# A change to a kernel

A Trainium2 kernel in raw Bass. Each change is traced through the code before it is run; then its result is given, and at the end why.

## The inputs

From the reference program:

~~~python
kernel_name = 'mk_decoder_preln_d1_seqx_r4_0ad0e3'
~~~

The reference program's inputs, by name, type and shape:

~~~text
x: float32 [8, 512, 256]
ctx_512: float32 [8, 512, 128]
L0_attn_W_qkv: float32 [768, 256]
L0_attn_b_qkv: float32 [768]
L0_attn_W_out: float32 [256, 256]
L0_attn_b_out: float32 [256]
L0_xattn_Wk: float32 [256, 256]
L0_xattn_bk: float32 [256]
L0_xattn_Wq: float32 [256, 256]
L0_xattn_bq: float32 [256]
L0_xattn_Wv: float32 [256, 256]
L0_xattn_bv: float32 [256]
L0_xattn_Wck: float32 [128, 256]
L0_xattn_bck: float32 [256]
L0_xattn_Wcq: float32 [256, 256]
L0_xattn_bcq: float32 [256]
L0_xattn_Wcv: float32 [128, 256]
L0_xattn_bcv: float32 [256]
L0_xattn_Wp: float32 [256, 256]
L0_xattn_bp: float32 [256]
L0_ffn_Wg: float32 [256, 16]
L0_ffn_w1: float32 [16, 256, 1024]
L0_ffn_w2: float32 [16, 1024, 256]
~~~

## The kernel

This version passes the check below. Parts that the changes do not touch are left out, as marked.

~~~python
from contextlib import ExitStack
import numpy as np
import concourse.bass as bass
from concourse import mybir
F32 = mybir.dt.float32
F16 = mybir.dt.float16
BF16 = mybir.dt.bfloat16
U32 = mybir.dt.uint32
ALU = mybir.AluOpType
ACT = mybir.ActivationFunctionType
AX_X = mybir.AxisListType.X
P = 128
NB, T, D, DC = 8, 512, 256, 128
H, HD = 16, 16
TT = T // P
FT = D // P
GH = 4
NG = H // GH
SLOTS = NG * TT * 2
S_UNITS = H * TT
RING_S = RING_K = 3
LEAD = 12
E, CAP, F = 16, NB * T // 16, 1024
FF = F // P
STACK = 96
MROWS = STACK + 2
WSCALE = 16.0
MSCALE = 1024.0
SM_SCALE = HD ** -0.5
P_RING = 4
NO_ROW = 65536
NEG = -1e30
LN_EPS = 1e-5
def q_from(kind, kt):
    return kt * P if kind == "B" else 0
class Body:
    def __init__(self, kind, prev, nxt, nx2, n, dn=0, route=False):
        self.kind, self.prev, self.nxt, self.nx2, self.route = kind, prev, nxt, nx2, route
        self.parity = n % 2
        self.fin = prev if prev in ("A", "C") else None
        self.attn_slot = 12 if kind else 7
        self.ln_slot = 5 if nx2 == "B" else 3
        self.n, self.dn = n, dn
        self.base, self.stride, self.i = {}, {}, 0
    def at(self, sem, k=0):
        return self.base[sem] + self.i * self.stride.get(sem, 0) + k if self.stride.get(sem, 0) \
            else self.base[sem] + k
    def batch(self, ahead=0):
        n = self.n + ahead
        if n < NB:
            return n + self.dn * self.i if self.dn else n
        b = (n - NB) // 2
        return b + (self.dn // 2) * self.i if self.dn else b
    def counts(self):
        c, run, prep, had = {}, self.kind is not None, self.nxt, self.prev is not None
        c["scores_q"] = c["max_done"] = (2 * (SLOTS - LEAD) if run else 0) + (2 * LEAD if prep else 0)
        groups = (3 if run else 0) + (1 if prep else 0)
# ... lines 58 to 74 left out
        c["ln_step"] = 3 * (ln + rt)
        c["x_bias"] = ln
        c["xT_out"] = c["xT_lo"] = 2 * ln
        c["ctx_in"] = 16 * int(self.nx2 == "C")
# ... lines 79 to 82 left out
        c["swap_in_0"] = c["swap_in_1"] = 16 * rope
        c["hi_out"] = c["lo_out"] = 4 if self.nx2 else 0
        c["parts_stored"] = 64 if self.nx2 else 0
        c["stack_in"] = 128 if prep else 0
# ... lines 87 to 95 left out
    def av(self, t):
        kind = self.kind if t >= 3 else self.prev
        if not kind:
            return None
        half = (t + 1) % 2
        unit = (t - 3 - half) % SLOTS
        first = q_from(kind, unit % 8 // 2)
        q0, q1 = max(first, half * T // 2), (half + 1) * T // 2
        return (t < 3, unit, q0, q1, q0 == first) if q0 < q1 else None
    def av_count(self, t):
        return sum(self.av(i) is not None for i in range(t + 1))
    def jobs(self):
        out = []
        if self.nxt:
            out += [(2, "v", 0), (4, "v", 1), (29, "negmax", 0)]
        if self.kind:
            out += [(5, "negmax", 1), (13, "negmax", 2), (21, "negmax", 3)]
        if self.nx2 == "A":
            out += [(7, "xT", 0), (8, "xT", 1)]
            out += [({-2: 9, -1: 17}[self.n] + 2 * j if self.n < 0 else 10 + 5 * j, "proj", j) for j in range(4)]
        if self.nx2 == "B":
            out += [(10, "xT", 0), (11, "xT", 1), (14, "proj", 0), (16, "proj", 1), (18, "proj", 2), (20, "proj", 3)]
        if self.nx2 == "C":
            out += [(7, "ctxT", 0), (9, "proj", 0), (11, "proj", 1), (14, "proj", 2), (17, "proj", 3)]
        if self.fin:
            out += [(23 + (self.nx2 == "B"), "out", 0), (27, "out", 1)] if self.kind else [(8, "out", 0), (9, "out", 1)]
        if self.route:
            out += [(19, "zT", 0), (20, "zT", 1), (22, "logits", 0), (25, "count", 0)]
        return sorted(out, key=lambda j: j[0])
    def freed(self, idx):
        if idx < 0:
            return ("rope_in" if self.n < 0 else "negmax_rows" if self.kind else "route_dve"), 0
        _, name, j = self.jobs()[idx]
        if name == "proj":
            return ("rope_in" if self.nx2 == "A" else "lo_out"), j + 1
        if name == "negmax":
            return "negmax_rows", (j if j else 4) if self.kind else 1
        return {"xT": ("xT_lo", j + 1), "ctxT": ("ctxT_lo", 1), "zT": ("zT_out", j + 1), "v": ("v_out", 2 * j + 2),
                "out": ("x_out", j + 1), "logits": ("route_dve", 2),
                "count": ("route_dve", 12)}[name]
ROUTE_STEPS = 18
# ... lines 137 to 164 left out
def stretches(eng, blocks):
    for times, bodies in blocks:
        if times == 1:
            for b in bodies:
                yield b
        else:
            with eng.Fori(0, times) as i:
                for b in bodies:
                    b.i = i
                    yield b
                    b.i = 0
def need(eng, sem, value):
    if not isinstance(value, int) or value > 0:
        eng.wait_ge(sem, value)
def build(nc, a):
    blocks, total = plan()
    ctx = ExitStack()
    with ctx:
        def sb(name, shape, dt):
            return ctx.enter_context(nc.sbuf_tensor(name, shape, dt))
        def sem(name):
            return ctx.enter_context(nc.semaphore(name))
        parts_dram = nc.dram_tensor("parts_scratch", [2, 2, 2, D, T], F16).ap()
        recip_dram = nc.dram_tensor("recip_scratch", [H, T], F32).ap()
        rows_dram = nc.dram_tensor("rows_scratch", [E * CAP, D], F32).ap()
        back_dram = nc.dram_tensor("back_scratch", [E * CAP, D + 2], F32).ap()
        psS = ctx.enter_context(nc.psum_tensor("psS", [P, RING_S, T], F32))
        psK = ctx.enter_context(nc.psum_tensor("psK", [P, RING_K, T], F32))
        psO = ctx.enter_context(nc.psum_tensor("psO", [P, T], F32))
        psM = ctx.enter_context(nc.psum_tensor("psM", [P, T], F32))
        X = sb("X", [P, NB, TT * D], F32)
        stack = sb("stack", [P, 2, 2, H * T], F16)
        probs = sb("probs", [P, P_RING, 2, T], F32)
        V = sb("V", [P, 2, TT, H * 2 * HD], F32)
        parts = sb("parts", [P, 2, FT, 2, T], F16)
        xn = sb("xn", [P, TT, D], F32)
        xT = sb("xT", [P, 2, FT, T], F16)
        U = sb("U", [P, 2, T], F32)
# ... lines 203 to 275 left out
        x0_in, x1_in, x_in, w_in, wqkv_in, bias_in, cst_in, w_hi, w_lo = (
            sem(n) for n in ("x0_in", "x1_in", "x_in", "w_in", "wqkv_in", "bias_in", "cst_in", "w_hi", "w_lo"))
        rows_zero, stack_set0, stack_set1, cst_set, v_ones, misc_set = (
            sem(n) for n in ("rows_zero", "stack_set0", "stack_set1", "cst_set", "v_ones", "misc_set"))
# ... lines 280 to 285 left out
        def s_unit(b, t, j):
            u = 2 * (t + LEAD) + j
            later = u >= S_UNITS
            return later, u % S_UNITS, 2 * t + j if b.kind else 2 * t + j - 2 * (SLOTS - LEAD)
        def has_s(b, later):
            return b.nxt if later else b.kind
        products = ((0, 0), (0, 1), (1, 0))
        def product(out, left, right, ks):
            steps = [(k, x, y) for k in ks for x, y in products]
            for k, x, y in steps:
                mm = nc.tensor.matmul(out, left(x, k), right(y, k), start=(k, x, y) == steps[0], stop=(k, x, y) == steps[-1])
            return mm
        def stack_of(parity, q_or_k):
            return stack[:, parity, q_or_k, :].rearrange("p (h t) -> p h t", h=H)
        def v_of(parity):
            return V[:, parity, :, :].rearrange("p k (h c) -> p k h c", h=H)
        def evacuated(b, t):
            if t == 2 and b.prev:
                return NG - 1
            return t // 8 - 1 if b.kind and t > 2 and t % 8 == 2 else None
        def expert_hi(act, e, c, loaded, which):
            src, dst, came, used, out = ((w1_sb[c], w1_parts[c], ew1_in[c], (hid_done, e * 4 - 4), w1_hi),
                                         (w2_sb[c], w2_parts[c], ew2_in[c], (y_done, e - 1), w2_hi))[which]
            act.wait_ge(came, loaded)
            need(act, *used)
            for k in range(2):
                n = src.shape[1] // 2
                o = nc.scalar.mul(dst[:, 0, n * k:n * (k + 1), :], src[:, n * k:n * (k + 1), :], WSCALE)
            o.then_inc(out, 1)
        block = ctx.enter_context(nc.Block())
        @block.sync
        def _(sp):
# ... lines 318 to 320 left out
            for j, src in enumerate((a["L0_attn_b_out"], a["L0_xattn_bp"])):
                sp.dma_start(bias_o[:, j, :], src.rearrange("(o n) -> o n", o=1).to_broadcast([P, D])).then_inc(bias_in, 16)
            for j, src in enumerate((a["L0_attn_b_qkv"][2 * D:3 * D], a["L0_xattn_bv"], a["L0_xattn_bcv"])):
                sp.dma_start(bias_v[:, j, :], src.rearrange("(o n) -> o n", o=1).to_broadcast([P, D])).then_inc(bias_in, 16)
            sp.dma_start(X[:, 1, :].rearrange("p (t d) -> p t d", t=TT),
                         a["x"][1].rearrange("(t p) d -> p t d", p=P)).then_inc(x1_in, 16)
            def load_rest():
                for n in range(2, NB):
                    sp.dma_start(X[:, n, :].rearrange("p (t d) -> p t d", t=TT),
                                 a["x"][n].rearrange("(t p) d -> p t d", p=P)).then_inc(x_in, 16)
            def load_weights():
                sp.dma_start(raw_o, a["W_out_T"].rearrange("(k p) n -> p k n", p=P)).then_inc(w_in, 16)
                for j, name in enumerate(("L0_xattn_Wq", "L0_xattn_Wk", "L0_xattn_Wv", "L0_xattn_Wcq")):
                    sp.dma_start(raw_x[:, j, :, :], a[name].rearrange("(k p) n -> p k n", p=P)).then_inc(w_in, 16)
                sp.dma_start(raw_c[:, 0, :], a["L0_xattn_Wck"]).then_inc(w_in, 16)
                sp.dma_start(raw_c[:, 1, :], a["L0_xattn_Wcv"]).then_inc(w_in, 16)
                sp.dma_start(raw_p, a["L0_xattn_Wp"].rearrange("(k p) n -> p k n", p=P)).then_inc(w_in, 16)
                sp.dma_start(wg[:, :, :], a["L0_ffn_Wg"].rearrange("(k p) n -> p k n", p=P)).then_inc(w_in, 16)
            for b in stretches(sp, blocks):
                np_ = 1 - b.parity
                jobs = b.jobs()
                for t in range(SLOTS):
# ... lines 343 to 348 left out
                    if b.n == 7 and t % 8 == 6:
                        sp.dma_start(rows_dram.rearrange("(j p r) d -> j p (r d)", j=NG, p=32)[t // 8],
                                     stack[64:96, 0, :, :].rearrange("p a n -> p (a n)").bitcast(F32)).then_inc(rows_zero, 16)
                        sp.dma_start(back_dram.rearrange("(j p r) d -> j p (r d)", j=NG, p=32)[t // 8, :, 0:8192],
                                     stack[64:96, 0, :, :].rearrange("p a n -> p (a n)").bitcast(F32)).then_inc(rows_zero, 16)
                        sp.dma_start(back_dram.rearrange("(j p r) d -> j p (r d)", j=NG, p=32)[t // 8, :, 8192:],
                                     stack[64:96, 0, 0, 0:128].bitcast(F32)).then_inc(rows_zero, 16)
                    if b.route and t == 14:
                        need(sp, s["x_out"], b.at("x_out", 2 if b.fin else 0))
# ... lines 358 to 360 left out
                    if t == 0 and b.nx2 == "C":
                        need(sp, s["ctxT_out"], b.at("ctxT_out"))
                        if b.n == 7:
                            sp.wait_ge(s["lo_out"], b.at("lo_out"))
                        sp.dma_start(ctx_sb, a["ctx"][bass.ds(b.batch(2), 1)].rearrange("o (t p) c -> p (o t) c", p=P)
                                     ).then_inc(s["ctx_in"], 16)
# ... lines 367 to 373 left out
                        for i in range(GH):
                            h = GH * g + i
                            sp.dma_start(packed[HD * (h % 8):HD * (h % 8 + 1), h // 8, :],
                                         U[32 * i:32 * i + HD, g % 2, :]).then_inc(s[f"packed_{g % 2}"], 16)
                            sp.dma_start(sums[8 * h:8 * h + 8, :],
                                         U[32 * i + HD:32 * i + HD + 1, g % 2, :]).then_inc(s[f"packed_{g % 2}"], 16)
                    if t == 5 and b.prev:
                        sp.wait_ge(s["recip_done"], b.at("recip_done", 1))
                        sp.dma_start(recip_dram.rearrange("h (c t) -> (h c) t", c=8), recip[:, :]).then_inc(s["recip_stored"], 16)
                        sp.wait_ge(s["recip_stored"], b.at("recip_stored", 16))
                        for ft in range(FT):
                            sp.dma_start(recipB[:, ft, :],
                                         recip_dram.rearrange("(f h o) t -> f h o t", f=FT, o=1)[ft].to_broadcast([8, HD, T])
                                         ).then_inc(s["recip_in"], 16)
                    if b.nxt and t == 2:
                        sp.wait_ge((stack_set0, stack_set1)[np_], 2)
                        sp.wait_ge(s["parts_stored"], b.at("parts_stored"))
                        for qk, slots in ((0, (0, 0, 1, 1)), (1, (0, 1, 0, 1))):
                            for j, part in enumerate(slots):
                                sp.dma_start(stack_of(np_, qk)[HD * j:HD * (j + 1), :, :],
                                             parts_dram[np_, qk, part].rearrange("(h d) t -> d h t", d=HD)
                                             ).then_inc(s["stack_in"], 16)
                    for slot, name, j in jobs:
                        if name != "proj":
                            continue
                        ft, qk = j // 2, j % 2
                        if b.nx2 == "A" and t == slot:
                            if b.n < 0:
                                need(sp, s["lo_out"], b.at("lo_out", j - 1))
                            sp.wait_ge(s["rope_in"], b.at("rope_in", j + 1))
                            for o in range(2):
                                sp.dma_start(rope_s[o::2, j % 2, :], rope_x[1 - o::2, j % 2, :]).then_inc(s[f"swap_in_{j % 2}"], 16)
                        if t == slot + (6 if b.nx2 == "A" else 1):
                            sp.wait_ge(s["lo_out"], b.at("lo_out", j + 1))
                            sp.dma_start(parts_dram[b.parity, qk, :, ft * P:(ft + 1) * P, :].rearrange("s p t -> p s t"),
                                         parts[:, qk, ft, :, :]).then_inc(s["parts_stored"], 16)
# ... lines 410 to 414 left out
            def load_rows(e, c):
                sp.dma_start(rows_sb[c], rows_dram[bass.ds(e * CAP, CAP), :].rearrange("(s p) m -> p s m", p=P)
                             ).then_inc(rows_in[c], 16)
# ... lines 418 to 433 left out
        def _(pe):
            pe.wait_ge(cst_in, 16)
            pe.wait_ge(wqkv_in, 16 * 8)
            for b in stretches(pe, blocks):
                np_ = 1 - b.parity
                if b.n == -1:
                    pe.wait_ge(cst_set, 6)
# ... lines 441 to 444 left out
                for t in range(SLOTS):
                    av = b.av(t)
                    if av:
                        prev, unit, q0, q1, first = av
                        par = np_ if prev else b.parity
                        g, kt = unit // 8, unit % 8 // 2
                        if first:
# ... lines 452 to 454 left out
                            if kt == 0:
                                need(pe, s["av_out"], b.at("av_out", int(b.prev is not None) + g))
                        for i in range(GH):
                            mm = nc.tensor.matmul(psO[32 * i:32 * i + 32, q0:q1], v_of(par)[:, kt, GH * g + i, :],
                                                  probs[:, (unit + i // 2) % P_RING, i % 2, q0:q1],
                                                  start=kt == 0 and q0 == 0, stop=kt == TT - 1, skip_group_check=True)
                        mm.then_inc(s["av_done"], 1)
                    def maxima(j):
                        later, u, k = s_unit(b, t, j)
                        kind = has_s(b, later)
                        if not kind:
                            return
                        par = np_ if later else b.parity
                        h, qt = u // TT, u % TT
                        if later and u == 0:
                            pe.wait_ge(s["stack_in"], b.at("stack_in", 128))
                        if u == 0 or u >= RING_S:
                            need(pe, s["max_done"], b.at("max_done", k - (RING_S - 1 if u else 0)))
                        n = (qt + 1) * P if kind == "B" else T
                        out = psS[:, u % RING_S, 0:n]
                        mm = nc.tensor.matmul(out, stack_of(par, 0)[0:STACK, h, qt * P:(qt + 1) * P],
                                              stack_of(par, 1)[0:STACK, h, 0:n], start=True, stop=kind != "B",
                                              skip_group_check=kind == "B")
                        if kind == "B":
                            mm = nc.tensor.matmul(psS[:, u % RING_S, n - P:n], ident_bf, mask_q, start=False, stop=True,
                                                  skip_group_check=True)
                        mm.then_inc(s["scores_q"], 1)
                    def exponents(i):
                        if not b.kind:
                            return
                        g, kt, w = t // 8, t % 8 // 2, 2 * t + i
# ... lines 486 to 503 left out
                    for idx, (slot, name, j) in enumerate(jobs):
# ... lines 505 to 507 left out
                        need(pe, s[freed[0]], b.at(*freed))
                        if name == "xT" or name == "zT":
                            route = name == "zT"
                            ln_no = int(b.nx2 in ("A", "B")) + 1 if route else 1
# ... lines 512 to 514 left out
                        elif name == "ctxT":
                            pe.wait_ge(s["ctx_in"], b.at("ctx_in", 16))
                            for tt in range(TT):
                                mm = nc.tensor.transpose(psM[:, tt * P:(tt + 1) * P], ctx_sb[:, tt, :], ident)
                        elif name == "proj":
                            ft, qk = j // 2, j % 2
                            if j == 0 and b.nx2 != "C":
# ... lines 522 to 529 left out
                                def w(x, k):
                                    if b.nx2 == "A":
                                        return wqkv[:, x, k, qk * D + ft * P:qk * D + (ft + 1) * P]
                                    return wx[:, 3 if b.nx2 == "C" else qk, x, k, ft * P:(ft + 1) * P]
# ... lines 534 to 576 left out
            def transpose_rows(c, loaded, free):
                pe.wait_ge(rows_in[c], loaded)
                need(pe, rows_lo, free)
                for m in range(FT):
                    for st in range(2):
                        mm = nc.tensor.transpose(psR[c][:, m * CAP + st * P:m * CAP + (st + 1) * P],
                                                 rows_sb[c][:, st, m * P:(m + 1) * P], ident)
                mm.then_inc(rowsT_done, 1)
            def hidden(e, c):
                pe.wait_ge(w1_lo, e + 1)
                pe.wait_ge(rows_lo, e + 1)
                for f2 in range(FF // 2):
                    need(pe, hid_lo, e * 4 + f2 - 3)
                    for i in range(2):
                        f = 2 * f2 + i
                        mm = product(psH[f2][:, i * CAP:(i + 1) * CAP], lambda x, k: w1_parts[c][:, x, k, f * P:(f + 1) * P],
                                     lambda y, k: rowsT[c][:, y, k, :], range(FT))
                    mm.then_inc(hid_done, 1)
            def output(e, c, free):
                pe.wait_ge(w2_lo, e + 1)
                pe.wait_ge(hid_lo, e * 4 + 4)
                need(pe, y_out, free)
                for st in range(2):
                    mm = product(psY[c][:, st * D:(st + 1) * D], lambda x, f: hT[c][:, x, f, st * P:(st + 1) * P],
                                 lambda y, f: w2_parts[c][:, y, f, :], range(FF))
                mm.then_inc(y_done, 1)
# ... lines 603 to 622 left out
        def _(act):
            act.dma_start(consts[:, :], a["consts"]).then_inc(cst_in, 16)
            act.dma_start(rope_cs, a["rope"].rearrange("s p t -> p s t")).then_inc(wqkv_in, 16)
            for j, name in enumerate(("A_bq", "A_bk", "L0_xattn_bq", "L0_xattn_bk", "L0_xattn_bcq", "L0_xattn_bck")):
                src = a["L0_attn_b_qkv"][D * j:D * (j + 1)] if j < 2 else a[name]
                with nc.allow_non_contiguous_dma("a bias per feature, once"):
                    act.dma_start(bias_qk[:, j, :], src.rearrange("(f p) -> p f", p=P)).then_inc(wqkv_in, 16)
            act.wait_ge(wqkv_in, 16 * 8)
            nc.scalar.mul(to_split[0][0][0], to_split[0][0][1], WSCALE).then_inc(w_hi, 1)
            for b in stretches(act, blocks):
                np_ = 1 - b.parity
                if b.n == 0:
                    act.wait_ge(w_lo, 5)
                jobs = b.jobs()
                for t in range(SLOTS):
                    if b.n == -1 and t == 16:
                        act.wait_ge(w_in, 16 * 9)
                        for dst, src in to_split[1][0:4]:
                            nc.scalar.mul(dst, src, WSCALE).then_inc(w_hi, 1)
                    if b.fin and t == b.attn_slot:
                        act.wait_ge(*((s["attn_mul"], b.at("attn_mul", 1)) if b.fin == "A" else
                                      (s["attn_sum"], b.at("attn_sum", 1))))
                        need(act, s["x_out"], b.at("x_out"))
                        nc.scalar.copy(attn[:, 0, :, :], recipB[:, :, :]).then_inc(s["attn_hi"], 1)
                    if b.n == 24 and t == 3:
                        act.wait_ge(s["av_done"], total["av_done"])
                        act.wait_ge(s["x_stored"], b.at("x_stored"))
                        act.wait_ge(s["back_set"], b.at("back_set"))
                        for c in range(2):
                            for which in range(2):
                                expert_hi(act, c, c, 16, which)
# ... lines 654 to 673 left out
                    for idx, (slot, name, j) in enumerate(jobs):
                        if slot == t and name in ("xT", "zT", "ctxT", "proj", "negmax"):
                            act.wait_ge(s["jobs_done"], b.at("jobs_done", idx + 1))
                            if name == "xT":
                                need(act, s["v_out"], b.at("v_out"))
                                nc.scalar.copy(xT[:, 0, j, :], psM[:, :]).then_inc(s["xT_out"], 1)
                            elif name == "zT":
                                nc.scalar.copy(zT[:, j, :], psM[:, :]).then_inc(s["zT_out"], 1)
                            elif name == "ctxT":
                                nc.scalar.copy(ctxT[:, 0, :], psM[:, :]).then_inc(s["ctxT_out"], 1)
                            elif name == "proj":
                                ft, qk = j // 2, j % 2
                                bias = bias_qk[:, 2 * "ABC".index(b.nx2) + qk, ft:ft + 1]
# ... lines 687 to 695 left out
                            else:
# ... lines 697 to 704 left out
                                act.wait_ge(s["negmax_rows"], b.at("negmax_rows", k))
                                par = b.parity if j else np_
                                for part in range(2):
                                    act.dma_start(stack_of(par, 0)[STACK + part:STACK + part + 1, GH * g:GH * (g + 1), :],
                                                  mrows[GH * part:GH * (part + 1), :]).then_inc(s[f"negmax_in_{g % 2}"], 16)
                        if name == "proj" and b.nx2 == "A" and t == slot + 5:
                            act.wait_ge(s["rope_out"], b.at("rope_out", j + 1))
                            if j == 0:
# ... lines 713 to 717 left out
            def rows_high(e, c):
                act.wait_ge(rowsT_done, e + 1)
                need(act, hid_done, e * 4 - 4)
                nc.scalar.copy(rowsT[c][:, 0, :, :], psR[c].rearrange("p (m s) -> p m s", m=FT)).then_inc(rows_hi, 1)
            def relu_high(e, c, f2):
                act.wait_ge(hid_done, e * 4 + f2 + 1)
                if f2 == 0:
                    need(act, y_done, e - 1)
                nc.scalar.activation(hT[c][:, 0, 2 * f2:2 * f2 + 2, :], psH[f2].rearrange("p (f s) -> p f s", f=2), ACT.Relu
                                     ).then_inc(hid_hi, 1)
            def step(e, c, loaded, ahead=True):
                relu_high(e, c, 0)
                if ahead:
                    expert_hi(act, e + 1, 1 - c, loaded, 0)
                for f2 in range(1, 4):
                    relu_high(e, c, f2)
                if ahead:
                    rows_high(e + 1, 1 - c)
                    expert_hi(act, e + 1, 1 - c, loaded, 1)
            rows_high(0, 0)
            rows_high(1, 1)
            for f2 in range(4):
                relu_high(0, 0, f2)
            step(1, 1, 32)
            with act.Fori(0, E // 2 - 2) as i:
                step(i * 2 + 2, 0, i * 16 + 32)
                step(i * 2 + 3, 1, i * 16 + 48)
            step(E - 2, 0, 16 * (E // 2))
            step(E - 1, 1, 0, ahead=False)
        @block.vector
        def _(dve):
            nc.vector.memset(minus_half[:, :], -0.5).then_inc(misc_set, 1)
            nc.vector.memset(gate_scale[:, :], WSCALE ** -2)
            nc.vector.memset(filled[:, :], 0.0).then_inc(misc_set, 1)
            def set_stack(par, done):
                rows = stack[64:96, par, :, :].rearrange("p a n -> p (a n)").bitcast(F32)
                nc.vector.memset(rows, 0.0).then_inc(done, 1)
                pair = float(np.array([MSCALE, MSCALE], np.float16).view(np.float32)[0])
                nc.vector.memset(stack[96:98, par, 1, :].bitcast(F32), pair).then_inc(done, 1)
            def expert_lo(e, c, which):
                src, dst, hi, out = ((w1_sb[c], w1_parts[c], w1_hi, w1_lo), (w2_sb[c], w2_parts[c], w2_hi, w2_lo))[which]
                dve.wait_ge(hi, e + 1)
                nc.vector.scalar_tensor_tensor(out=dst[:, 1, :, :], in0=src, scalar=WSCALE, in1=dst[:, 0, :, :],
                                               op0=ALU.mult, op1=ALU.subtract).then_inc(out, 1)
            def split_low(high, low, k):
                dve.wait_ge(w_hi, k)
                nc.vector.scalar_tensor_tensor(out=low[0], in0=low[1], scalar=WSCALE, in1=high[0],
                                               op0=ALU.mult, op1=ALU.subtract).then_inc(w_lo, 1)
            def layernorm(b, batch, t, first, k):
                if t in (first, first + 1):
                    for tt in range(2 * (t - first), 2 * (t - first) + 2):
                        o = nc.vector.bn_stats(stats[:, tt, :], X[:, bass.ds(batch, 1), tt * D:(tt + 1) * D].rearrange("p o d -> p (o d)"))
                if t == first + 1:
                    o.then_inc(s["bn_done"], 1)
# ... lines 772 to 794 left out
            for b in stretches(dve, blocks):
                np_ = 1 - b.parity
                jobs = b.jobs()
                ln = int(b.nx2 in ("A", "B"))
                for t in range(SLOTS):
                    if b.nx2 == "B" and t == b.ln_slot:
                        need(dve, s["x_out"], b.at("x_out"))
                    if b.route and t == 12:
# ... lines 803 to 815 left out
                    if (b.kind and t in (4, 12, 20)) or (b.nxt and t == 28):
                        g = (t // 8 + 1) % NG
                        k = t // 8 + 1 if b.kind else 1
                        done = 2 * (t - 4) + 8 if b.kind else 16
                        view = negmax[:, g % 2, :].rearrange("p (h q) -> p q h", h=GH)
                        dve.wait_ge(s["max_done"], b.at("max_done", done))
                        need(dve, s["negmax_rows"], b.at("negmax_rows", k - 1))
                        nc.vector.tensor_scalar(mparts[:, :, 0, :], view, 1.0 / MSCALE, None, ALU.mult
                                                ).then_inc(s["negmax_hi"], 1)
                        dve.wait_ge(s["negmax_hi"], b.at("negmax_hi", k))
                        nc.vector.scalar_tensor_tensor(out=mparts[:, :, 1, :], in0=view, scalar=1.0 / MSCALE,
                                                       in1=mparts[:, :, 0, :], op0=ALU.mult, op1=ALU.subtract
                                                       ).then_inc(s["negmax_split"], 1)
                    if t == 5 and b.prev:
                        dve.wait_ge(s["packed_0"], b.at("packed_0"))
                        dve.wait_ge(s["packed_1"], b.at("packed_1", 128))
                        need(dve, s["recip_stored"], b.at("recip_stored"))
                        nc.vector.reciprocal(recip[:, :], sums[:, :]).then_inc(s["recip_done"], 1)
                    if b.n == 24 and t == 5:
                        for c in range(2):
                            for which in range(2):
                                expert_lo(c, c, which)
                    if ln and t in range(b.ln_slot, b.ln_slot + 4):
                        if b.nx2 == "A" and t == 3:
                            if b.n < 0:
                                dve.wait_ge(*((x0_in, 16) if b.n == -2 else (x1_in, 16)))
                            elif b.n == 0:
                                dve.wait_ge(x_in, 16 * (NB - 2))
                        layernorm(b, b.batch(2), t, b.ln_slot, 1)
                    if b.n == -2 and t == 7:
                        split_low(*to_split[0], 1)
                        dve.wait_ge(cst_in, 16)
                        nc.vector.tensor_copy(ident_bf, ident).then_inc(cst_set, 1)
                        nc.vector.tensor_copy(ident_h[:, :], ident).then_inc(cst_set, 1)
                        for j, dst in ((1, mask_q), (2, mask_k), (3, tri)):
                            nc.vector.tensor_copy(dst, consts[:, j * P:(j + 1) * P]).then_inc(cst_set, 1)
                        nc.vector.memset(ones_bf[:, :], 1.0).then_inc(cst_set, 1)
                        set_stack(0, stack_set0)
                    if b.n == -1 and t == 16:
                        nc.vector.tensor_scalar(bias_qk[:, 2:6, :], bias_qk[:, 2:6, :], WSCALE, None, ALU.mult)
                        for o in range(4):
                            split_low(to_split[1][o], to_split[1][4 + o], o + 2)
                    if b.n == -1 and t == 0:
                        dve.wait_ge(wqkv_in, 16 * 8)
                        dve.wait_ge(bias_in, 16 * 5)
                    if b.n == -2 and t == 25:
                        nc.vector.memset(V[:, :, :, :].rearrange("p a k (h c) -> p (a k) h c", h=H)[:, :, :, HD:2 * HD], 1.0
                                         ).then_inc(v_ones, 1)
                    if b.n == -1 and t == 9:
                        set_stack(1, stack_set1)
                    for idx, (slot, name, j) in enumerate(jobs):
                        if slot != t:
                            continue
                        done = b.at("jobs_done", idx + 1)
                        if name == "proj" and b.nx2 != "A":
                            ft, qk = j // 2, j % 2
                            dve.wait_ge(s["hi_out"], b.at("hi_out", j + 1))
                            nc.vector.scalar_tensor_tensor(
                                out=parts[:, qk, ft, 1, :], in0=psM[:, :],
                                scalar=bias_qk[:, 2 * "ABC".index(b.nx2) + qk, ft:ft + 1], in1=parts[:, qk, ft, 0, :],
                                op0=ALU.add, op1=ALU.subtract).then_inc(s["lo_out"], 1)
                        elif name == "xT":
                            dve.wait_ge(s["xT_out"], b.at("xT_out", j + 1))
                            nc.vector.tensor_tensor(xT[:, 1, j, :], psM[:, :], xT[:, 0, j, :], ALU.subtract).then_inc(s["xT_lo"], 1)
                        elif name == "ctxT":
                            dve.wait_ge(s["ctxT_out"], b.at("ctxT_out", 1))
                            nc.vector.tensor_tensor(ctxT[:, 1, :], psM[:, :], ctxT[:, 0, :], ALU.subtract).then_inc(s["ctxT_lo"], 1)
                        elif name == "v":
                            dve.wait_ge(s["jobs_done"], done)
                            for i in range(2):
                                tt = 2 * j + i
                                nc.vector.scalar_tensor_tensor(
                                    out=v_of(np_)[:, tt, :, 0:HD],
                                    in0=psM[:, i * D:(i + 1) * D].rearrange("p (h c) -> p h c", h=H), scalar=1.0 / WSCALE,
                                    in1=bias_v[:, "ABC".index(b.nxt), :].rearrange("p (h c) -> p h c", h=H),
                                    op0=ALU.mult, op1=ALU.add).then_inc(s["v_out"], 1)
                        elif name == "out":
                            dve.wait_ge(s["jobs_done"], done)
                            need(dve, s["x_bias"], b.at("x_bias", 0))
                            xs = X[:, bass.ds(b.batch(-1), 1), 2 * j * D:2 * (j + 1) * D].rearrange("p o d -> p (o d)")
                            nc.vector.scalar_tensor_tensor(out=xs, in0=psM[:, :], scalar=1.0 / WSCALE, in1=xs,
                                                           op0=ALU.mult, op1=ALU.add).then_inc(s["x_out"], 1)
                    for slot, name, j in jobs:
                        if name == "proj" and b.nx2 == "A" and t == slot + 4:
                            dve.wait_ge(s["rope_sin"], b.at("rope_sin", j + 1))
                            nc.vector.tensor_tensor(rope_s[:, j % 2, :], rope_s[:, j % 2, :], rope_c[:, j % 2, :], ALU.add).then_inc(s["rope_out"], 1)
                    if b.route:
                        layernorm(b, b.batch(-1) if b.kind is None else b.batch(-2), t, 12, ln + 1)
                        step = [2 * 0]
                        def chain(ins, k):
                            ins.then_inc(s["route_dve"], 1)
                            dve.wait_ge(s["route_dve"], b.at("route_dve", k))
                        def wide(j):
                            return rt[:, j, :].rearrange("p (t e) -> p t e", e=E)
                        def over(j):
                            return rs[:, j, :, None].to_broadcast([P, TT, E])
# ... lines 912 to 930 left out
                        if t == 25:
# ... lines 932 to 939 left out
                            chain(nc.vector.scalar_tensor_tensor(out=rs[:, 8, :], in0=rs[:, 4, :], scalar=float(CAP),
                                                                 in1=rs[:, 7, :], op0=ALU.mult, op1=ALU.add), 17)
                            chain(nc.vector.tensor_scalar(rs[:, 9, :], rs[:, 6, :], -float(NO_ROW), float(NO_ROW),
                                                          ALU.mult, ALU.add), 18)
                            need(dve, s["back_set"], b.at("back_set", 1))
                            nc.vector.tensor_copy(back[:, :, D + 1], token_no)
                            nc.vector.tensor_tensor(scatter_to[:, :], rs[:, 8, :], rs[:, 9, :], ALU.add
                                                    ).then_inc(s["index_out"], 1)
                            nc.vector.tensor_scalar(token_no, token_no, -float(T), None, ALU.add)
            def rows_low(e, c):
                dve.wait_ge(rows_hi, e + 1)
                nc.vector.tensor_tensor(rowsT[c][:, 1, :, :], psR[c].rearrange("p (m s) -> p m s", m=FT), rowsT[c][:, 0, :, :],
                                        ALU.subtract).then_inc(rows_lo, 1)
            def relu_low(e, c, split=False):
                for f2 in range(FF // 2):
                    if split and f2 == 1:
                        expert_lo(e + 1, 1 - c, 0)
                    dve.wait_ge(hid_hi, e * 4 + f2 + 1)
                    nc.vector.scalar_tensor_tensor(out=hT[c][:, 1, 2 * f2:2 * f2 + 2, :], in0=psH[f2].rearrange("p (f s) -> p f s", f=2),
                                                   scalar=0.0, in1=hT[c][:, 0, 2 * f2:2 * f2 + 2, :],
                                                   op0=ALU.max, op1=ALU.subtract).then_inc(hid_lo, 1)
            def result(e, c, loaded, put):
                dve.wait_ge(back_in[c], loaded)
                dve.wait_ge(y_done, e + 1)
                need(dve, put_done[c], put)
                nc.vector.tensor_scalar(put_to[:, c, :], back_sb[c][:, :, D + 1], -1.0, float(NO_ROW), ALU.mult, ALU.add)
                for st in range(2):
                    o = nc.vector.scalar_tensor_tensor(out=eo_sb[c][:, st, :], in0=psY[c][:, st * D:(st + 1) * D],
                                                       scalar=back_sb[c][:, st, D:D + 1], in1=back_sb[c][:, st, 0:D],
                                                       op0=ALU.mult, op1=ALU.add)
                o.then_inc(y_out, 1)
            def step(e, c, loaded, put):
                relu_low(e, c, split=True)
                rows_low(e + 1, 1 - c)
                result(e - 1, 1 - c, loaded, put)
                expert_lo(e + 1, 1 - c, 1)
            rows_low(0, 0)
            rows_low(1, 1)
            relu_low(0, 0)
            step(1, 1, 16, 0)
            step(2, 0, 16, 0)
            with dve.Fori(0, E // 2 - 2) as i:
                step(i * 2 + 3, 1, i * 16 + 32, i * 32 + 32)
                step(i * 2 + 4, 0, i * 16 + 32, i * 32 + 32)
            relu_low(E - 1, 1)
            for c in range(2):
                result(E - 2 + c, c, 16 * (E // 2), 16 * (E - 2))
        @block.gpsimd
        def _(pool):
            pool.wait_ge(misc_set, 2)
            pool.wait_ge(wqkv_in, 16 * 8)
            pool.wait_ge(bias_in, 16 * 5)
            def rstd_of(b, k):
                need(pool, s["ln_var"], b.at("ln_var", k))
                nc.gpsimd.tensor_tensor(rstd[:, :], lnt[:, 6, :], minus_half[:, :], ALU.pow).then_inc(s["ln_rstd"], 1)
            for b in stretches(pool, blocks):
                jobs = b.jobs()
                ln = int(b.nx2 in ("A", "B"))
                for t in range(SLOTS):
                    if ln and t == b.ln_slot + 1:
                        rstd_of(b, 1)
                    if ln and t == b.ln_slot + 4:
                        need(pool, s["ln_out"], b.at("ln_out", 1))
                        xs = X[:, bass.ds(b.batch(2), 1), :].rearrange("p o (t d) -> p (o t) d", t=TT)
                        bo = bias_o[:, 0 if b.nx2 == "A" else 1, None, :].to_broadcast([P, TT, D])
                        nc.gpsimd.tensor_tensor(xs, xs, bo, ALU.add).then_inc(s["x_bias"], 1)
                    if t == 6 and b.prev:
                        pool.wait_ge(s["recip_in"], b.at("recip_in", 16 * FT))
                        pool.wait_ge(s["packed_0"], b.at("packed_0"))
                        pool.wait_ge(s["packed_1"], b.at("packed_1", 128))
                        nc.gpsimd.tensor_tensor(attn_b if b.prev == "B" else recipB[:, :, :], packed[:, :, :],
                                                recipB[:, :, :], ALU.mult).then_inc(s["attn_mul"], 1)
                        if b.prev == "C":
                            pool.wait_ge(s["attn_mul"], b.at("attn_mul", 1))
                            nc.gpsimd.tensor_tensor(recipB[:, :, :], attn_b, recipB[:, :, :], ALU.add
                                                    ).then_inc(s["attn_sum"], 1)
                    if b.fin and t == b.attn_slot + int(b.kind is not None):
                        pool.wait_ge(s["attn_hi"], b.at("attn_hi", 1))
                        nc.gpsimd.tensor_tensor(attn[:, 1, :, :], recipB[:, :, :], attn[:, 0, :, :], ALU.subtract
                                                ).then_inc(s["attn_out"], 1)
                    for slot, name, j in jobs:
                        if name == "proj" and b.nx2 == "A":
                            if t == slot + 1:
                                pool.wait_ge(s["rope_in"], b.at("rope_in", j + 1))
                                if j > 1 or b.n < 0:
                                    need(pool, s["rope_out"], b.at("rope_out", j - 1))
                                nc.gpsimd.tensor_tensor(rope_c[:, j % 2, :], rope_x[:, j % 2, :], rope_cs[:, 0, :], ALU.mult
                                                        ).then_inc(s["rope_cos"], 1)
                                pool.wait_ge(s["rope_cos"], b.at("rope_cos", j + 1))
                                pool.wait_ge(s[f"swap_in_{j % 2}"], b.at(f"swap_in_{j % 2}", 32 * (j // 2 + 1)))
                                nc.gpsimd.tensor_tensor(rope_s[:, j % 2, :], rope_s[:, j % 2, :], rope_cs[:, 1, :], ALU.mult
                                                        ).then_inc(s["rope_sin"], 1)
                            if t == slot + 5:
                                pool.wait_ge(s["hi_out"], b.at("hi_out", j + 1))
                                nc.gpsimd.tensor_tensor(parts[:, j % 2, j // 2, 1, :], rope_s[:, j % 2, :], parts[:, j % 2, j // 2, 0, :],
                                                        ALU.subtract).then_inc(s["lo_out"], 1)
                    if b.route and t == 13:
                        rstd_of(b, ln + 1)
                    if b.route and t == 15:
                        need(pool, s["back_scattered"], b.at("back_scattered"))
                        need(pool, s["x_out"], b.at("x_out", 2 if b.fin else 0))
                        gb = b.batch(-1) if b.kind is None else b.batch(-2)
                        nc.gpsimd.tensor_copy(back[:, :, 0:D], X[:, bass.ds(gb, 1), :].rearrange("p o (t d) -> p (o t) d", t=TT)
                                              ).then_inc(s["back_set"], 1)
                    if b.route and t == 28:
                        pool.wait_ge(s["index_out"], b.at("index_out", 1))
                        nc.gpsimd.tensor_tensor(back[:, :, D], rs[:, 3, :], gate_scale[:, :], ALU.mult).then_inc(s["gate_set"], 1)
                        pool.wait_ge(rows_zero, 16 * NG * 3)
                        pool.wait_ge(s["gate_set"], b.at("gate_set", 1))
                        for tt in range(TT):
                            nc.gpsimd.indirect_dma_start(
                                out=rows_dram[:, :], out_offset=bass.IndirectOffsetOnAxis(ap=scatter_to[:, tt:tt + 1], axis=0),
                                in_=xn[:, tt, :], in_offset=None, bounds_check=E * CAP - 1, oob_is_err=False
# ... lines 1053 to 1059 left out
            def load_back(e):
                nc.gpsimd.dma_start(back_sb[e % 2], back_dram[e * CAP:(e + 1) * CAP, :].rearrange("(s p) m -> p s m", p=P)
                                    ).then_inc(back_in[e % 2], 16)
            pool.wait_ge(s["back_scattered"], total["back_scattered"])
            pool.wait_ge(s["av_out"], total["av_out"])
            for e in range(2):
                load_back(e)
            pool.wait_ge(s["x_stored"], total["x_stored"])
            for e in range(E):
                c = e % 2
                pool.wait_ge(y_out, e + 1)
                if e + 2 < E:
                    load_back(e + 2)
# ... lines 1073 to 1077 left out
def _constants():
# ... lines 1079 to 1082 left out
    before = (i[:, None] < i[None, :]).astype(np.float32)
    number = np.tile(np.arange(E, dtype=np.float32), (P, TT))
# ... lines 1085 to 1092 left out
def kernel(**inputs):
# ... lines 1094 to 1108 left out
    for name, v in arrays.items():
        feed[f"in_{name}_dram"] = v
        aps[name] = nc.dram_tensor(f"in_{name}_dram", v.shape, _mybir.dt.from_np(v.dtype), kind="ExternalInput").ap()
    aps["out"] = nc.dram_tensor("out_0_dram", (NB, T, D), _mybir.dt.from_np(_np.dtype("float32")), kind="ExternalOutput").ap()
# ... lines 1113 to 1116 left out
~~~

## The check

Each version is built for the chip and then run in the instruction-level simulator with its race detector on. The run must end, and the outputs must be finite and agree with the reference within bounds. A version can fail by a data race, a semaphore race, a deadlock, NaN or inf, wrong values, a read of memory that it has not written, or a refusal by the build. The simulator fills memory that was never written with NaN and refuses most reads of bytes that still belong to an earlier tile.

## Change 1, to the kernel above

~~~diff
--- before.py
+++ after.py
@@ -38,8 +38,8 @@
         self.kind, self.prev, self.nxt, self.nx2, self.route = kind, prev, nxt, nx2, route
         self.parity = n % 2
         self.fin = prev if prev in ("A", "C") else None
-        self.attn_slot = 12 if kind else 7
-        self.ln_slot = 5 if nx2 == "B" else 3
+        self.attn_slot = 16 if kind else 7
+        self.ln_slot = 5 if nx2 == "B" else 2
         self.n, self.dn = n, dn
         self.base, self.stride, self.i = {}, {}, 0
     def at(self, sem, k=0):
@@ -111,8 +111,8 @@
         if self.kind:
             out += [(5, "negmax", 1), (13, "negmax", 2), (21, "negmax", 3)]
         if self.nx2 == "A":
-            out += [(7, "xT", 0), (8, "xT", 1)]
-            out += [({-2: 9, -1: 17}[self.n] + 2 * j if self.n < 0 else 10 + 5 * j, "proj", j) for j in range(4)]
+            out += [(6, "xT", 0), (7, "xT", 1)]
+            out += [({-2: 9, -1: 17}[self.n] + 2 * j if self.n < 0 else (8, 13, 20, 24)[j], "proj", j) for j in range(4)]
         if self.nx2 == "B":
             out += [(10, "xT", 0), (11, "xT", 1), (14, "proj", 0), (16, "proj", 1), (18, "proj", 2), (20, "proj", 3)]
         if self.nx2 == "C":
@@ -386,7 +386,6 @@
                                          recip_dram.rearrange("(f h o) t -> f h o t", f=FT, o=1)[ft].to_broadcast([8, HD, T])
                                          ).then_inc(s["recip_in"], 16)
                     if b.nxt and t == 2:
-                        sp.wait_ge((stack_set0, stack_set1)[np_], 2)
                         sp.wait_ge(s["parts_stored"], b.at("parts_stored"))
                         for qk, slots in ((0, (0, 0, 1, 1)), (1, (0, 1, 0, 1))):
                             for j, part in enumerate(slots):
@@ -467,6 +466,8 @@
                         par = np_ if later else b.parity
                         h, qt = u // TT, u % TT
                         if later and u == 0:
+                            if b.n in (-1, 0):
+                                pe.wait_ge((stack_set0, stack_set1)[np_], 2)
                             pe.wait_ge(s["stack_in"], b.at("stack_in", 128))
                         if u == 0 or u >= RING_S:
                             need(pe, s["max_done"], b.at("max_done", k - (RING_S - 1 if u else 0)))
@@ -635,7 +636,7 @@
                     act.wait_ge(w_lo, 5)
                 jobs = b.jobs()
                 for t in range(SLOTS):
-                    if b.n == -1 and t == 16:
+                    if b.n == -1 and t == 9:
                         act.wait_ge(w_in, 16 * 9)
                         for dst, src in to_split[1][0:4]:
                             nc.scalar.mul(dst, src, WSCALE).then_inc(w_hi, 1)
@@ -749,11 +750,6 @@
             nc.vector.memset(minus_half[:, :], -0.5).then_inc(misc_set, 1)
             nc.vector.memset(gate_scale[:, :], WSCALE ** -2)
             nc.vector.memset(filled[:, :], 0.0).then_inc(misc_set, 1)
-            def set_stack(par, done):
-                rows = stack[64:96, par, :, :].rearrange("p a n -> p (a n)").bitcast(F32)
-                nc.vector.memset(rows, 0.0).then_inc(done, 1)
-                pair = float(np.array([MSCALE, MSCALE], np.float16).view(np.float32)[0])
-                nc.vector.memset(stack[96:98, par, 1, :].bitcast(F32), pair).then_inc(done, 1)
             def expert_lo(e, c, which):
                 src, dst, hi, out = ((w1_sb[c], w1_parts[c], w1_hi, w1_lo), (w2_sb[c], w2_parts[c], w2_hi, w2_lo))[which]
                 dve.wait_ge(hi, e + 1)
@@ -836,7 +832,7 @@
                             for which in range(2):
                                 expert_lo(c, c, which)
                     if ln and t in range(b.ln_slot, b.ln_slot + 4):
-                        if b.nx2 == "A" and t == 3:
+                        if b.nx2 == "A" and t == b.ln_slot:
                             if b.n < 0:
                                 dve.wait_ge(*((x0_in, 16) if b.n == -2 else (x1_in, 16)))
                             elif b.n == 0:
@@ -850,8 +846,7 @@
                         for j, dst in ((1, mask_q), (2, mask_k), (3, tri)):
                             nc.vector.tensor_copy(dst, consts[:, j * P:(j + 1) * P]).then_inc(cst_set, 1)
                         nc.vector.memset(ones_bf[:, :], 1.0).then_inc(cst_set, 1)
-                        set_stack(0, stack_set0)
-                    if b.n == -1 and t == 16:
+                    if b.n == -1 and t == 9:
                         nc.vector.tensor_scalar(bias_qk[:, 2:6, :], bias_qk[:, 2:6, :], WSCALE, None, ALU.mult)
                         for o in range(4):
                             split_low(to_split[1][o], to_split[1][4 + o], o + 2)
@@ -861,8 +856,6 @@
                     if b.n == -2 and t == 25:
                         nc.vector.memset(V[:, :, :, :].rearrange("p a k (h c) -> p (a k) h c", h=H)[:, :, :, HD:2 * HD], 1.0
                                          ).then_inc(v_ones, 1)
-                    if b.n == -1 and t == 9:
-                        set_stack(1, stack_set1)
                     for idx, (slot, name, j) in enumerate(jobs):
                         if slot != t:
                             continue
@@ -988,7 +981,13 @@
         def _(pool):
             pool.wait_ge(misc_set, 2)
             pool.wait_ge(wqkv_in, 16 * 8)
-            pool.wait_ge(bias_in, 16 * 5)
+            def set_stack(par, done):
+                rows = stack[64:96, par, :, :].rearrange("p a n -> p (a n)").bitcast(F32)
+                nc.gpsimd.memset(rows, 0.0).then_inc(done, 1)
+                pool.wait_ge(done, 1)
+                pair = float(np.array([MSCALE, MSCALE], np.float16).view(np.float32)[0])
+                nc.gpsimd.memset(stack[96:98, par, 1, :].bitcast(F32), pair).then_inc(done, 1)
+                pool.wait_ge(done, 2)
             def rstd_of(b, k):
                 need(pool, s["ln_var"], b.at("ln_var", k))
                 nc.gpsimd.tensor_tensor(rstd[:, :], lnt[:, 6, :], minus_half[:, :], ALU.pow).then_inc(s["ln_rstd"], 1)
@@ -999,10 +998,18 @@
                     if ln and t == b.ln_slot + 1:
                         rstd_of(b, 1)
                     if ln and t == b.ln_slot + 4:
+                        if b.n == -2:
+                            pool.wait_ge(bias_in, 16 * 5)
                         need(pool, s["ln_out"], b.at("ln_out", 1))
                         xs = X[:, bass.ds(b.batch(2), 1), :].rearrange("p o (t d) -> p (o t) d", t=TT)
                         bo = bias_o[:, 0 if b.nx2 == "A" else 1, None, :].to_broadcast([P, TT, D])
                         nc.gpsimd.tensor_tensor(xs, xs, bo, ALU.add).then_inc(s["x_bias"], 1)
+                    if b.n == -2 and t == 8:
+                        pool.wait_ge(s["x_bias"], b.at("x_bias", 1))
+                    if b.n == 0 and t == 0:
+                        pool.wait_ge(s["lo_out"], b.at("lo_out"))
+                    if (b.n, t) in ((-2, 8), (0, 0)):
+                        set_stack(*((0, stack_set0) if b.n else (1, stack_set1)))
                     if t == 6 and b.prev:
                         pool.wait_ge(s["recip_in"], b.at("recip_in", 16 * FT))
                         pool.wait_ge(s["packed_0"], b.at("packed_0"))
~~~

### Trace

1. The hunks, in order.
 - `Body.__init__`: `attn_slot` goes 12 to 16 when `kind` is set. `ln_slot` goes 3 to 2 unless `nx2 == "B"`.
 - `jobs()`: for `nx2 == "A"`, xT moves to slots 6, 7. Proj moves to 8, 13, 20, 24 for n >= 0 (was 10, 15, 20, 25).
 - SP, t == 2: the wait on `stack_set*` is removed. PE gains it at the first later unit, in bodies -1 and 0.
 - ACT and DVE weight splits, and the `bias_qk` scaling, move from slot 16 to slot 9 of body -1.
 - `set_stack` moves from DVE to GpSimd: stack 0 at (-2, 8), stack 1 at (0, 0), with waits on `done`.
 - DVE: the X load wait follows `b.ln_slot`.
 - GpSimd: the `bias_in` wait moves to the first bias add. Waits on `x_bias` and `lo_out` are added before the two `set_stack` calls.

2. Job list for a middle A body (n = 3): v 2, v 4, negmax 5, xT 6, xT 7, proj0 8, negmax 13, proj1 13, proj2 20, negmax 21, out 23, proj3 24, out 27, negmax 29. Does the tie at 13 break psM reuse? The sort is stable and negmax is appended first, so all engines iterate negmax2 then proj1. PE takes `freed` of the preceding index, negmax_rows 2, before proj1, and ACT handles them in the same order. The last job is still slot 29, so `freed(-1)` = `negmax_rows` at its base still fits. Closed.

3. Layernorm at slots 2 to 5. xT0 is transposed at PE slot 6, after DVE slot 5. GpSimd runs `rstd_of` at 3 and the bias add at 6, behind `ln_out`. In slot 6 the add now precedes the `recip_in` wait. It needs DVE slot 5, which needs `packed_1` 128 from SP, which is fed by earlier PE and ACT work and not by GpSimd slot 6. No cycle. The interior of layernorm is left out; it is called with `b.ln_slot`, so its printed steps shift together.

4. xT overwrite: v jobs at slots 2 and 4 read the old xT, and the write is now at 6. ACT waits `jobs_done` idx+1 for the transpose, and PE issued that only after `freed` of v1, `v_out` 4. Those v results imply that the reads completed. Closed.

5. Rope ring, two deep, for n >= 0. SP swaps at 8, 13, 20, 24 and stores at slot+6 = 14, 19, 26, 30.
 - Swap j=2 at 20 overwrites `rope_s[0]`. Its last reader is the subtract at GpSimd 13, and SP waited `lo_out` 1 at 14.
 - Swap j=3 at 24: SP waited `lo_out` 2 at 19.
 - Swap j=0 of the next body at 8: SP waited `lo_out` 4 at 30. All stores fit below SLOTS = 32.
 - `rope_x`: ACT writes j=2 at 20 after waiting `rope_out` 1 at 13, and j=3 at 24 after `rope_out` 2 at 18. `rope_out` follows `rope_sin`, which waited for both the cosine read and the swap.
 - `rope_c`: GpSimd waits `rope_out` j-1 for j > 1. -style wait aside, for j=0, 1 it waited `hi_out` 4 in the previous body, and that follows `rope_out` 4.

6. Cycles among those slots: DVE 12 waits `rope_sin` 1, from GpSimd 9, from SP and ACT 8, from PE 8. ACT 13 waits `rope_out` 1 from DVE 12, and GpSimd 13 waits `hi_out` 1. At GpSimd 25 the loop meets proj2's subtract before proj3's cosine; the subtract needs `hi_out` 3 from ACT 25, from DVE 24. ACT 29 does proj3's high half before negmax0. Every dependence goes to the same or an earlier slot, without a loop.

7. attn at 16, with the low half at GpSimd 17. Could the route step at GpSimd 15, `b.at("x_out", 2 if b.fin else 0)`, now block slot 17? That would be a deadlock if a body had kind, fin and route together. Outs come at 23 or 24 and 27 there, and DVE runs the route's layernorm at 12. `b.batch(-2)` for a running body means that the batch two bodies back is routed, which fits kind C with prev B, so `fin` is None. At n = 24 kind is None, `attn_slot` is 7 and the outs are at 8 and 9. plan is left out, but a printed zT at 19 with outs at 23 and 27 admits no sensible other pairing. The suspicion closes as far as the lines show.
 `recipB` is refilled at SP slot 5 of the next body after `recip_done`. DVE reaches that after its out jobs, which follow PE's use of both halves of attn. Safe.

8. The stack memsets. GpSimd writes SBUF rows 64:96 and 96:98 through fp32 views, which is legal for it. SP's DMAs fill `HD * j`, rows 0 to 63, so they are disjoint. ACT's negmax rows are 96 and 97 of index 0, while the memset there takes index 1. Increments are 1 then 2 with a wait after each, from one engine. PE waits for 2, so no value is ambiguous.

9. Who reads before PE's wait? A later unit 0 has 2*(t+12) = 64, so t = 20. In body -1, np_ = 0 and stack_set0 was raised in body -2. In body 0, np_ = 1 and stack_set1 is raised at slot 0. Scores of body 0 use stack 0, already awaited; body 1 uses stack 1, awaited in body 0. At n == 7 SP reads rows 64:96. It has waited on `lo_out` values that derive from PE jobs issued after PE's own wait at body -1, so the removed SP wait is replaced transitively.

10. Was the removed SP wait also guarding the overwrite of stack rows 0:64 by readers of the last body? `stack_set` is met once and guards nothing later. For n >= 1 the packing at slot 2 comes first in SP's text. Its exact wait is left out, but that order is unchanged.

11. Could body 0 be inside `Fori`, repeating `set_stack(1)` under live readers? Body 0 has no previous attention, while bodies 2 and 4 need prev "A"; `self.prev` is fixed per traced body. Body 0 must therefore be peeled. The `lo_out` wait at its base counts subtracts that GpSimd itself finished by body -1 slot 28. The `x_bias` wait at (-2, 8) is met by the add at slot 6. Neither blocks.

12. Weight splits at slot 9 of body -1. ACT waits `w_in` 144; the function issues 1+4+1+1+1+1 = 9 DMAs. The call site is left out. SP's printed waits in body -1 before slot 17 concern only `parts_stored` from body -2, so even a call after slot 9 does not wait for ACT. DVE takes `w_hi` 2 to 5 in order. `bias_qk` is scaled after the slot-0 wait `wqkv_in` 128, and body -1's own projections use columns 0 and 1, not 2:6. Where raw and split weights lie is left out.

13. `bias_in`: GpSimd's first bias read is the add at (-2, 6), now directly behind the wait for 80. DVE still waits in body -1 slot 0, before v at slot 2. `x0_in` and `x1_in` now guard slot 2, where bn_stats begins.

14. Nothing found fails. The riskiest new access is GpSimd's memset of stack 1 in body 0, closed by PE's `stack_set1` wait at slot 20. The remaining doubt is in unseen aliases of the weight buffers and in the unseen parts of plan. The forecast is a pass.

Verdict before the run: it passes the check (chance of passing: 84 in 100).

### Result

The version passed the check.

## Why change 1 passed

A near version failed with a data race:

~~~text
RaceCondition: Serialization hazard (Pool instruction with Q7 core 4 writing SBUF partitions 64-79 then Pool instruction with Q7 core 0 writing SBUF partitions 64-79): the earlier instruction is Pool instruction #7 and engine Pool is only synchronized with Pool instructions through #6 when the current instruction issues; two Q7 cores both reading, or both writing, the same 16 SBUF partitions at the same time can corrupt data and hang the Pool engine (seen on trn2 hardware). Make the Pool engine wait for the earlier instruction's completion before it issues the current one.
Earlier instruction:
[cut]
~~~

From that version to this one (the hunks that bear on the fault; 3 others are left out):

~~~diff
--- before.py
+++ after.py
@@ -985,6 +985,8 @@
                 rows = stack[64:96, par, :, :].rearrange("p a n -> p (a n)").bitcast(F32)
                 nc.gpsimd.memset(rows, 0.0).then_inc(done, 1)
+                pool.wait_ge(done, 1)
                 pair = float(np.array([MSCALE, MSCALE], np.float16).view(np.float32)[0])
                 nc.gpsimd.memset(stack[96:98, par, 1, :].bitcast(F32), pair).then_inc(done, 1)
+                pool.wait_ge(done, 2)
             def rstd_of(b, k):
                 need(pool, s["ln_var"], b.at("ln_var", k))
@@ -1003,4 +1005,8 @@
                         bo = bias_o[:, 0 if b.nx2 == "A" else 1, None, :].to_broadcast([P, TT, D])
                         nc.gpsimd.tensor_tensor(xs, xs, bo, ALU.add).then_inc(s["x_bias"], 1)
+                    if b.n == -2 and t == 8:
+                        pool.wait_ge(s["x_bias"], b.at("x_bias", 1))
+                    if b.n == 0 and t == 0:
+                        pool.wait_ge(s["lo_out"], b.at("lo_out"))
                     if (b.n, t) in ((-2, 8), (0, 0)):
                         set_stack(*((0, stack_set0) if b.n else (1, stack_set1)))
~~~

The riskiest change is moving `set_stack` to GpSimd. `stack[64:96, ...]` starts at partition 64, so core 0 writes 64-79. In a 128-partition instruction starting at 0, core 4 writes 64-79. The Trainium skill's GPSIMD page says consecutive Pool instructions are no barrier between Q7 cores. The message supplies the deciding rule: two cores both writing the same 16 partitions need a completion wait, even when the bytes differ.

The near version reported core 4, then core 0, on 64-79, with Pool synchronized only through #6. The earlier instruction #7 is likely the bias add that increments `x_bias`: it is the last Pool compute instruction before the memset at (-2, 8). The passing version adds `pool.wait_ge(s["x_bias"], b.at("x_bias", 1))` before it. For stack 1, `pool.wait_ge(s["lo_out"], b.at("lo_out"))` covers the last full-width subtract of body -1. Afterwards the waits on `done` hold back the next full-width instruction, which would give the reverse pairs: core 0 then core 4 on 64-79 after the first memset, and core 0 then core 6 on 96-111 after the second, whose `stack[96:98, ...]` starts at partition 96. `pool.wait_ge(done, 2)` covers both. Each of those waits removed alone is not run. In the original kernel the memsets ran on DVE, so the pair did not exist.

On a chip. No chip run of this version is shown, and a pass in the simulator leaves that open.

The trace in hindsight. The forecast was right. The pass rested on steps 8, 9 and 11, which followed the memsets, PE's wait for 2 and the two new Pool waits. Step 8 saw "a wait after each, from one engine" but used it only for semaphore values, and step 11 asked only whether the waits block. The Q7-core overlap they prevent was never raised, so the main risk stayed unexamined. Step 7 guessed at plan, step 11 inferred the peeling of body 0, and steps 3, 10 and 12 leaned on left-out parts of layernorm, the packing waits, and the weight-load call and buffers. The pass settles those doubts for the simulator only.

To carry over. When a memset on a partition slice that does not start at 0 moves to GpSimd, count Q7 cores from each operand's start and require a completion wait between it and the neighbouring full-width Pool instructions, before and after, even if their bytes are disjoint.
